# A change to a kernel

A Trainium2 kernel in Tile for eight cores. Each change is traced through the code before it is run; then its result is given, and at the end why.

## The inputs

From the reference program:

~~~python
kernel_name = 'mk_xattn_ffn_d1_seqx_r4_5dd2bf'
~~~

The reference program's inputs, by name, type and shape, before any split over the cores:

~~~text
x: bfloat16 [4, 1024, 256]
ctx_1024: bfloat16 [4, 154, 256]
L0_xattn_Wq: bfloat16 [256, 256]
L0_xattn_bq: bfloat16 [256]
L0_xattn_Wk: bfloat16 [256, 256]
L0_xattn_bk: bfloat16 [256]
L0_xattn_Wv: bfloat16 [256, 256]
L0_xattn_bv: bfloat16 [256]
L0_xattn_Wo: bfloat16 [256, 256]
L0_xattn_bo: bfloat16 [256]
L0_ffn_router_w: bfloat16 [256, 8]
L0_ffn_router_b: bfloat16 [8]
L0_ffn_expert_up: bfloat16 [8, 1024, 256]
L0_ffn_expert_down: bfloat16 [8, 256, 1024]
~~~

## The kernel

This version passes the check below.

~~~python
from concourse import bass, mybir
from concourse.replica_groups import CoreAddress, get_dma_mask_from_physical, logical_to_physical_core_id
BF = mybir.dt.bfloat16
F32 = mybir.dt.float32
F16 = mybir.dt.float16
I32 = mybir.dt.int32
U32 = mybir.dt.uint32
ACTF = mybir.ActivationFunctionType
ALU = mybir.AluOpType
AX = mybir.AxisListType
ENG = mybir.EngineType
GROUP = [list(range(8))]
T, D, H, S, E = 512, 256, 16, 154, 8
HT = 256
NS = 512
EPS = 1e-5
CORES = ("core_a", "core_b", "hbm")
def input_shard_spec():
    return {
        "x": (("core_a", "core_b"), "hbm", None),
        "ctx_1024": (("core_a", "core_b"), None, None),
        "L0_ffn_expert_up": (None, CORES, None),
        "L0_ffn_expert_down": (None, None, CORES),
    }
def kernel(tc, ins, outs):
    nc = tc.nc
    out = outs[0]
    V, A, P, G = nc.vector, nc.scalar, nc.tensor, nc.gpsimd
    with tc.sbuf_pool(name="sb", bufs=1) as sb, tc.psum_pool(name="ps", bufs=1) as ps:
        def b1(shape, dt, name):
            return ps.tile(shape, dt, tag="b1", bufs=4, name=name)
        def b2(shape, dt, name):
            return ps.tile(shape, dt, tag="b2", bufs=2, name=name)
        wall = sb.tile([128, 4, 8, 2, 512], BF, name="wall")
        obig = sb.tile([128, 8, 4, D], BF, name="obig")
        with tc.collective(replica_groups=GROUP, shared_outs=[wall[:], obig[:]], sems=7) as cc:
            with tc.manual_schedule(engines={ENG.PE, ENG.Activation, ENG.DVE, ENG.Pool, ENG.SP}):
                body(tc, nc, ins, out, V, A, P, G, sb, b1, b2, wall, obig, cc)
def body(tc, nc, ins, out, V, A, P, G, sb, b1, b2, wall, obig, cc):
    x = sb.tile([128, 4, D], BF, name="x")
    w4 = sb.tile([128, 4, 2, D], BF, name="w4")
    ctx = sb.tile([77, 2, D], BF, name="ctx")
    up = sb.tile([128, 8, D], BF, name="up")
    dn = sb.tile([128, 8, 2, 128], BF, name="dn")
    rows = sb.tile([128, 4, D], BF, name="rows")
    rw = sb.tile([128, 2, E], BF, name="rw")
    rb = sb.tile([128, E], BF, name="rb")
    ident = sb.tile([128, 128], BF, name="ident")
    ones = sb.tile([128, 128], BF, name="ones")
    avg = sb.tile([128, 128], BF, name="avg")
    m8 = sb.tile([128, 8], BF, name="m8")
    m2 = sb.tile([128, 4], BF, name="m2")
    tri = sb.tile([128, 128], BF, name="tri")
    warm = sb.tile([128, 512], BF, name="warm")
    iota = sb.tile([128, NS], F16, name="iota")
    e8 = sb.tile([128, E], F32, name="e8")
    cmin = sb.tile([1, 2, E], F32, name="cmin")
    epst = sb.tile([128, 1], F32, name="epst")
    shift = sb.tile([128, 1], F32, name="shift")
    nhalf = sb.tile([128, 2], F32, name="nhalf")
    econst = sb.tile([128, 1], F32, name="econst")
    cT = sb.tile([128, 2, S], BF, name="cT")
    ct4 = sb.tile([128, 2, 4, 32], BF, name="ct4")
    kT = sb.tile([128, 2, 160], BF, name="kT")
    va = sb.tile([128, H, 17], BF, name="va")
    vt = sb.tile([128, 4, 4, 17], BF, name="vt")
    yes = [sb.tile([128, 2, HT], BF, name="ye%d" % i) for i in range(2)]
    xgs = [sb.tile([128, 2, 768], BF, name="xg%d" % h) for h in range(2)]
    xv = ins["x"][0].rearrange("(n p) d -> p n d", p=128)
    upv = ins["L0_ffn_expert_up"].rearrange("e p d -> p e d")
    dnv = ins["L0_ffn_expert_down"].rearrange("e (p t) f -> p e t f", t=2)
    def load_w(eng, i, nm):
        eng.dma_start(out=w4[:, i], in_=ins["L0_xattn_" + nm].rearrange("(t p) d -> p t d", p=128))
    V.memset(rb[:], 0.0)
    nc.sync.dma_start(out=x[:, 0:2], in_=xv[:, 0:2])
    nc.scalar.dma_start(out=ctx[:], in_=ins["ctx_1024"][0].rearrange("(p t) d -> p t d", t=2))
    load_w(nc.scalar, 0, "Wk")
    load_w(nc.sync, 2, "Wq")
    nc.sync.dma_start(out=up[:, 0:4], in_=upv[:, 0:4])
    nc.sync.dma_start(out=dn[:, 0:4], in_=dnv[:, 0:4])
    load_w(nc.sync, 1, "Wv")
    nc.sync.dma_start(out=x[:, 2:4], in_=xv[:, 2:4])
    nc.sync.dma_start(out=up[:, 4:8], in_=upv[:, 4:8])
    nc.sync.dma_start(out=dn[:, 4:8], in_=dnv[:, 4:8])
    load_w(nc.sync, 3, "Wo")
    nc.sync.dma_start(out=rw[:], in_=ins["L0_ffn_router_w"].rearrange("(t p) e -> p t e", p=128))
    nc.sync.dma_start(out=rb[0:1], in_=ins["L0_ffn_router_b"].rearrange("(o d) -> o d", o=1))
    A.preload_act_table_set("natural_log_exp_and_others")
    V.memset(rows[:], 0.0)
    V.memset(ones[:], 1.0)
    V.memset(avg[:], 1.0 / 128)
    V.memset(warm[:], 0.0)
    V.memset(ident[:], 1.0)
    V.memset(m8[:], 1.0)
    V.memset(m2[:], 1.0)
    V.memset(tri[:], 1.0)
    V.memset(epst[:], EPS)
    V.memset(shift[:], -30.0)
    V.memset(nhalf[:], -0.5)
    V.memset(econst[:], 2.718281828459045)
    V.memset(cmin[:, 0], 1.0)
    V.memset(cmin[:, 1], 0.0)
    V.memset(kT[:], 0.0)
    V.memset(ct4[:], 0.0)
    V.memset(va[:, :, 16:17], 1.0)
    for i, nm in ((1, "bk"), (0, "bq"), (2, "bv"), (3, "bo")):
        G.dma_start(out=rows[0:1, i], in_=ins["L0_xattn_" + nm].rearrange("(o d) -> o d", o=1))
        if i == 0:
            G.affine_select(out=ident[:], in_=ident[:], compare_op=ALU.is_equal, fill=0.0, base=0,
                            pattern=[[-1, 128]], channel_multiplier=1)
    G.affine_select(out=m8[:], in_=m8[:], compare_op=ALU.is_ge, fill=0.0, base=0,
                    pattern=[[-16, 8]], channel_multiplier=1)
    G.affine_select(out=m8[:], in_=m8[:], compare_op=ALU.is_ge, fill=0.0, base=15,
                    pattern=[[16, 8]], channel_multiplier=-1)
    G.affine_select(out=m2[:], in_=m2[:], compare_op=ALU.is_ge, fill=0.0, base=0,
                    pattern=[[-32, 4]], channel_multiplier=1)
    G.affine_select(out=m2[:], in_=m2[:], compare_op=ALU.is_ge, fill=0.0, base=25,
                    pattern=[[32, 4]], channel_multiplier=-1)
    G.affine_select(out=tri[:], in_=tri[:], compare_op=ALU.is_gt, fill=0.0, base=0,
                    pattern=[[1, 128]], channel_multiplier=-1)
    G.iota(iota[:], pattern=[[1, NS]], base=0, channel_multiplier=0, allow_small_or_imprecise_dtypes=True)
    G.iota(e8[:], pattern=[[1, E]], base=0, channel_multiplier=0, allow_small_or_imprecise_dtypes=True)
    G.tensor_copy(out=vt[:, :, :, 16], in_=m2[:, None, :].to_broadcast([128, 4, 4]))
    def pads():
        for tl in xgs:
            G.memset(tl[:, :, NS:768], 0.0)
        for tl in yes:
            G.memset(tl[:], 0.0)
    wT = sb.tile([128, 4, 2, D], BF, name="wT")
    bcol = sb.tile([128, 4], F32, name="bcol")
    bob = sb.tile([128, 2, 128], BF, name="bob")
    km = sb.tile([128, 2, 8, 128], BF, name="km")
    kt = sb.tile([128, 2, 8, 32], BF, name="kt")
    xT = sb.tile([128, 4, 2, 128], BF, name="xT")
    qT = sb.tile([128, 2, T], BF, name="qT")
    x1 = sb.tile([128, 4, D], F32, name="x1")
    xb = sb.tile([128, 4, D], BF, name="xb")
    lg = sb.tile([128, 4, E], F32, name="lg")
    ob = sb.tile([128, 4, D], BF, name="ob")
    wmine = sb.tile([128, 4, 2, 512], BF, name="wmine")
    hs = [{"ks": (2 * h, 2 * h + 1), "h": h} for h in range(2)]
    def tl(h, shape, dt, nm):
        t_ = sb.tile(shape, dt, name="%s%d" % (nm, h))
        hs[h][nm] = t_
        return t_
    def weight_T(i, copy, ps=b1):
        pt = ps([128, 2, D], BF, "pt")
        for di in range(2):
            for do in range(2):
                P.transpose(pt[:, di, do * 128:(do + 1) * 128], w4[:, i, do, di * 128:(di + 1) * 128], ident[:])
        copy(out=wT[:, i], in_=pt[:])
    def bias_cols(i, dst, copy=V.tensor_copy, wide=None):
        pb = b1([128, 2], F32, "pb")
        for t in range(2):
            P.matmul(pb[:, t:t + 1], lhsT=rows[:, i, t * 128:(t + 1) * 128], rhs=ones[:, 0:1], start=True, stop=True)
        copy(out=dst, in_=pb[:, :, None].to_broadcast([128, 2, wide]) if wide else pb[:])
    def ln_stats(h, src, nm):
        st, mv = tl(h, [128, 2, 6], F32, nm + "st"), tl(h, [128, 2, 2], F32, nm)
        for i, k in enumerate(hs[h]["ks"]):
            V.bn_stats(out=st[:, i], in_=src[:, k])
        for i in range(2):
            V.bn_aggr(out=mv[:, i], in_=st[:, i])
    def rstd1(h):
        rs = tl(h, [128, 2], F32, "rs1")
        if h == 0:
            A.activation(out=rs[:], in_=hs[h]["l1"][:, :, 1], func=ACTF.Ln, bias=epst[:])
            A.activation(out=rs[:], in_=rs[:], func=ACTF.Exp, scale=-0.5)
        else:
            G.tensor_scalar(out=rs[:], in0=hs[h]["l1"][:, :, 1], scalar1=EPS, scalar2=None, op0=ALU.add)
            G.tensor_tensor(out=rs[:], in0=rs[:], in1=nhalf[:], op=ALU.pow)
    def normal(h, eng, src, dst, mv, rs):
        for i, k in enumerate(hs[h]["ks"]):
            eng.tensor_scalar(out=dst[:, k], in0=src[:, k], scalar1=mv[:, i, 0:1], scalar2=rs[:, i:i + 1],
                              op0=ALU.subtract, op1=ALU.mult)
    xn = sb.tile([128, 4, D], BF, name="xn")
    def xn_T(h, copy):
        xnT = tl(h, [128, 2, HT], BF, "xnT")
        pt = b1([128, 2, HT], BF, "pt")
        for i, k in enumerate(hs[h]["ks"]):
            for d in range(2):
                P.transpose(pt[:, d, i * 128:(i + 1) * 128], xn[:, k, d * 128:(d + 1) * 128], ident[:])
        copy(out=xnT[:], in_=pt[:])
    def q_mm(h):
        pq = hs[h]["pq"] = b1([128, 2, HT], F32, "pq")
        for t in range(2):
            for d in range(2):
                P.matmul(pq[:, t], lhsT=wT[:, 2, d, t * 128:(t + 1) * 128], rhs=hs[h]["xnT"][:, d],
                         start=d == 0, stop=d == 1)
    def q_out(h, t, act):
        qs = slice(h * HT, (h + 1) * HT)
        pq = hs[h]["pq"][:, t]
        if act:
            A.activation(out=qT[:, t, qs], in_=pq, func=ACTF.Identity, bias=bcol[:, t:t + 1])
        else:
            V.tensor_scalar(out=qT[:, t, qs], in0=pq, scalar1=bcol[:, t:t + 1], scalar2=None, op0=ALU.add)
    def mask_keys(eng, t, g):
        hsl = slice(4 * g, 4 * g + 4)
        eng.tensor_tensor(out=km[:, t, hsl], in0=kT[:, t, None, 0:128].to_broadcast([128, 4, 128]),
                          in1=m8[:, hsl, None].to_broadcast([128, 4, 128]), op=ALU.mult)
    def mask_tail(eng, t):
        eng.tensor_tensor(out=kt[:, t], in0=kT[:, t, None, 128:160].to_broadcast([128, 8, 32]),
                          in1=m8[:, :, None].to_broadcast([128, 8, 32]), op=ALU.mult)
    def chunk_T(c, copy, ps=b1):
        pt = ps([128, 2, 512], BF, "pt")
        for j in range(2):
            e = 2 * c + j
            for b in range(2):
                P.transpose(pt[:, j, b * 128:(b + 1) * 128], up[:, e, b * 128:(b + 1) * 128], ident[:])
                P.transpose(pt[:, j, 256 + b * 128:384 + b * 128], dn[:, e, b], ident[:])
        hs[0]["chunk"] = pt
        if copy:
            chunk_out(c, copy)
    def chunk_out(c, copy):
        for j in range(2) if c == 0 else (slice(0, 2),):
            copy(out=wmine[:, c, j], in_=hs[0]["chunk"][:, j])
    def chunk_send(c):
        inc = cc.remote_dma_broadcast_einops(
            wall[:, c].rearrange("p r e f -> p r (e f)"), wmine[:, c].rearrange("p e f -> p (e f)"),
            remote_sem=cc.sems[c], repeat="R p f -> S p R f")
        cc.wait_inc(cc.sems[c], inc, acquire=[wall[:, c]])
    def raw_T(h, copy):
        pt = b1([128, 2, 2, 128], BF, "pt")
        for i in range(2):
            for d in range(2):
                P.transpose(pt[:, i, d], x[:, 2 * h + i, d * 128:(d + 1) * 128], ident[:])
        copy(out=xT[:, 2 * h:2 * h + 2], in_=pt[:])
    def values():
        pv = b1([128, 2, D], F32, "pv")
        for i in range(2):
            for d in range(2):
                P.matmul(pv[:, i], lhsT=cT[:, d, 0:128] if i == 0 else ct4[:, d].rearrange("p a b -> p (a b)"),
                         rhs=wT[:, 1, d], start=d == 0, stop=False)
            P.matmul(pv[:, i], lhsT=ones[:], rhs=rows[:, 2], start=False, stop=True)
        V.tensor_copy(out=va[:, :, 0:16], in_=pv[:, 0].rearrange("p (h d) -> p h d", h=H))
        V.tensor_tensor(out=vt[:, :, :, 0:16], in0=pv[:, 1].rearrange("p (g h d) -> p g h d", g=4, h=4),
                        in1=m2[:, None, :, None].to_broadcast([128, 4, 4, 16]), op=ALU.mult)
    def score_pre(h):
        hs[h]["psc"] = b2([128, 4, HT], F32, "psc")
        return hs[h]["psc"][:, 0:2].rearrange("p a b -> p (a b)")
    def score(h, u, now=True):
        psc = hs[h].pop("psc", None) or b2([128, 4, HT], F32, "psc")
        for j in range(4):
            if u < 4:
                t = u // 2
                lhsT = km[:, t, (4 * u + j) % 8]
            else:
                t = j // 2
                lhsT = kt[:, t, 4 * (j % 2):4 * (j % 2) + 4].rearrange("p a b -> p (a b)")
            P.matmul(psc[:, j], lhsT=lhsT, rhs=qT[:, t, h * HT:(h + 1) * HT], start=True, stop=True)
        hs[h]["psc", u] = psc
        if now:
            score_exp(h, u)
    def score_exp(h, u):
        psc = hs[h]["psc", u]
        pe = sb.tile([128, 4, HT], BF, tag="pe", bufs=5, name="pe")
        A.activation(out=pe[:], in_=psc[:], func=ACTF.Exp, bias=shift[:], scale=0.25)
        hs[h]["pe", u] = pe
    def attend(h, u, pavs=None, lhs=None, tiles=(0, 1)):
        if "pav" not in hs[h]:
            hs[h]["pav"] = [b1([128, H, 17], F32, "pav%d" % k) for k in range(2)]
        for k in range(2):
            for j in range(4):
                if u < 4:
                    o, rhs = hs[h]["pav"][k][:, 4 * u + j, :], va[:, 4 * u + j, :]
                else:
                    o, rhs = hs[h]["pav"][k][:, 4 * j:4 * j + 4, :], vt[:, j]
                P.matmul(o, lhsT=hs[h]["pe", u][:, j, k * 128:(k + 1) * 128], rhs=rhs, start=u == 0 and j == 0,
                         stop=(u == 4 and j == 3), skip_group_check=True)
    def norm_sums(h, k):
        if k == 0:
            tl(h, [128, 2, H], F32, "rl")
        V.reciprocal(out=hs[h]["rl"][:, k], in_=hs[h]["pav"][k][:, :, 16])
    def sum_check(h):
        rc, ok = tl(h, [128, 2, H], F32, "rc"), tl(h, [128, 2, H], BF, "ok")
        V.tensor_scalar(out=rc[:], in0=hs[h]["rl"][:], scalar1=1e-20, scalar2=1e30, op0=ALU.max, op1=ALU.min)
        V.tensor_tensor(out=ok[:], in0=rc[:], in1=hs[h]["rl"][:], op=ALU.is_equal)
    def sum_flag(h):
        pf = b1([128, 2 * H], F32, "pf")
        P.matmul(pf[:], lhsT=ones[:], rhs=hs[h]["ok"][:].rearrange("p k h -> p (k h)"), start=True, stop=True)
        fl = tl(h, [1, 1], I32, "fl")
        with nc.allow_low_precision(reason="a count of at most 4096 is exact"):
            V.tensor_reduce(out=fl[:], in_=pf[0:1], axis=AX.X, op=ALU.add)
    def unless_safe(h, gelu):
        good = nc.values_load(hs[h]["fl"][:], engines=[ENG.PE, ENG.Activation, ENG.DVE], min_val=0,
                              max_val=256 * H, skip_runtime_bounds_check_because="a count of at most 4096 rows")
        with tc.If(good < 256 * H, preferred_fallthrough_block=False):
            if gelu:
                A.preload_act_table_set("natural_log_exp_and_others")
            for i in range(2):
                attend_max(h, i)
                post_pre(h, i)
                post_mm(h, i)
            for i in range(2):
                post_stats(h, i)
            post_aggr(h)
            A.activation(out=hs[h]["rs2"][:], in_=hs[h]["l2"][:, :, 1], func=ACTF.Ln, bias=epst[:])
            A.activation(out=hs[h]["rs2"][:], in_=hs[h]["rs2"][:], func=ACTF.Exp, scale=-0.5)
            post_copy(h, V.tensor_copy)
            if gelu:
                A.preload_act_table_set("gelu_and_others")
    def attend_max(h, i):
        tok = slice((2 * h + i) * 128, (2 * h + i + 1) * 128)
        for c in range(2):
            for g in range(2):
                pm = b1([128, 4, 128], F32, "pm")
                P.matmul(pm[:], lhsT=qT[:, c, tok], rhs=km[:, c, 4 * g:4 * g + 4], start=True, stop=True)
                A.copy(out=sm[:, 4 * g:4 * g + 4, 0:128], in_=pm[:])
            pm = b1([128, 8, 32], F32, "pm")
            P.matmul(pm[:], lhsT=qT[:, c, tok], rhs=kt[:, c], start=True, stop=True)
            A.copy(out=sm[:, :, 128:S], in_=pm[:, :, 0:26])
            V.tensor_reduce(out=mx[:], in_=sm[:], axis=AX.X, op=ALU.max)
            V.tensor_tensor(out=sm[:], in0=sm[:], in1=mx[:, :, None].to_broadcast([128, 8, S]), op=ALU.subtract)
            V.memset(et[:], 0.0)
            A.activation(out=em[:], in_=sm[:, :, 0:128], func=ACTF.Exp, scale=0.25)
            A.activation(out=et[:, :, 0:26], in_=sm[:, :, 128:S], func=ACTF.Exp, scale=0.25)
            pT = b1([128, 8, 128], BF, "pm")
            for j in range(8):
                P.transpose(pT[:, j], em[:, j], ident[:])
            V.tensor_copy(out=eT[:, 0:8], in_=pT[:])
            pT = b1([128, 2, 128], BF, "pm")
            for j in range(2):
                P.transpose(pT[:, j], et[:, 4 * j:4 * j + 4].rearrange("p a b -> p (a b)"), ident[:])
            V.tensor_copy(out=eT[:, 8:10], in_=pT[:])
            pa = b1([128, 8, 17], F32, "pm")
            for j in range(8):
                P.matmul(pa[:, j], lhsT=eT[:, j], rhs=va[:, 8 * c + j], start=j == 0, stop=False, skip_group_check=True)
            for j in range(2):
                P.matmul(pa[:, 4 * j:4 * j + 4], lhsT=eT[:, 8 + j], rhs=vt[:, 2 * c + j], start=False, stop=j == 1,
                         skip_group_check=True)
            V.reciprocal(out=mx[:], in_=pa[:, :, 16])
            V.tensor_tensor(out=hs[h]["ao"][:, i, 8 * c:8 * c + 8], in0=pa[:, :, 0:16],
                            in1=mx[:, :, None].to_broadcast([128, 8, 16]), op=ALU.mult)
        av = hs[h]["ao"][:, i].rearrange("p h d -> p (h d)")
        pT = b1([128, 2, 128], BF, "pm")
        for d in range(2):
            P.transpose(pT[:, d], av[:, d * 128:(d + 1) * 128], ident[:])
        V.tensor_copy(out=hs[h]["aT"][:, i], in_=pT[:])
    sm = sb.tile([128, 8, S], F32, name="sm")
    mx = sb.tile([128, 8], F32, name="mx")
    em = sb.tile([128, 8, 128], BF, name="em")
    et = sb.tile([128, 8, 32], BF, name="et")
    eT = sb.tile([128, 10, 128], BF, name="eT")
    def attn_out(h, k):
        if k == 0:
            tl(h, [128, 2, H, 16], BF, "ao")
        V.tensor_tensor(out=hs[h]["ao"][:, k], in0=hs[h]["pav"][k][:, :, 0:16],
                        in1=hs[h]["rl"][:, k, :, None].to_broadcast([128, H, 16]), op=ALU.mult)
    def attn_T(h, i, copy, ps=b1):
        pt = ps([128, 2, 128], BF, "pt")
        if i == 0:
            tl(h, [128, 2, 2, 128], BF, "aT")
        av = hs[h]["ao"][:, i].rearrange("p h d -> p (h d)")
        for d in range(2):
            P.transpose(pt[:, d], av[:, d * 128:(d + 1) * 128], ident[:])
        copy(out=hs[h]["aT"][:, i], in_=pt[:])
    rw2 = sb.tile([128, 2, 2, E], BF, name="rw2")
    mw2 = sb.tile([128, 3, 2, E], BF, name="mw2")
    rbb = sb.tile([128, E], F32, name="rbb")
    def split(dst, src, shape, nm):
        hi32 = sb.tile(shape, F32, name=nm)
        G.tensor_copy(out=dst[0], in_=src)
        G.tensor_copy(out=hi32[:], in_=dst[0])
        G.tensor_tensor(out=dst[1], in0=src, in1=hi32[:], op=ALU.subtract)
    def router_weights1():
        pr = b1([128, 2, E], F32, "pr")
        for d in range(2):
            P.matmul(pr[:, 0], lhsT=ones[:], rhs=rw[:, d], start=d == 0, stop=d == 1)
        P.matmul(pr[:, 1], lhsT=ones[:], rhs=rb[:], start=True, stop=True)
        rwc = sb.tile([128, 2, E], F32, name="rwc")
        for d in range(2):
            V.scalar_tensor_tensor(out=rwc[:, d], in0=pr[:, 0], scalar=-1.0 / D, in1=rw[:, d],
                                   op0=ALU.mult, op1=ALU.add)
        V.tensor_copy(out=rbb[:], in_=pr[:, 1])
        split((rw2[:, :, 0], rw2[:, :, 1]), rwc[:], [128, 2, E], "rwh")
    def router_weights2():
        pr = b1([128, 3, E], F32, "pr")
        for i in range(2):
            for o in range(2):
                for w in range(2):
                    P.matmul(pr[:, i], lhsT=w4[:, 3, o, i * 128:(i + 1) * 128], rhs=rw2[:, o, w],
                             start=o + w == 0, stop=o + w == 2)
        for o in range(2):
            for w in range(2):
                P.matmul(pr[:, 2], lhsT=bob[:, o], rhs=rw2[:, o, w], start=o + w == 0, stop=o + w == 2)
        mw = sb.tile([128, 3, E], F32, name="mw")
        A.copy(out=mw[:], in_=pr[:])
        split((mw2[:, :, 0], mw2[:, :, 1]), mw[:], [128, 3, E], "mwh")
    def post_pre(h, i):
        if ("po", i) not in hs[h]:
            if h:
                po = b1([128, 2, D], F32, "po")
                hs[h]["po", 0], hs[h]["po", 1] = po[:, 0], po[:, 1]
            else:
                hs[h]["po", i] = b1([128, D], F32, "po")[:]
        po = hs[h]["po", i]
        P.matmul(po, lhsT=ones[:], rhs=rows[:, 3], start=True, stop=False)
        P.matmul(po, lhsT=ident[:], rhs=x[:, 2 * h + i], start=False, stop=False)
    def post_mm(h, i):
        po = hs[h]["po", i]
        for d in range(2):
            P.matmul(po, lhsT=hs[h]["aT"][:, i, d], rhs=wT[:, 3, d], start=False, stop=d == 1)
    def post_stats(h, i):
        if "l2" not in hs[h]:
            tl(h, [128, 2, 6], F32, "l2st")
            tl(h, [128, 2, 2], F32, "l2")
        V.bn_stats(out=hs[h]["l2st"][:, i], in_=hs[h]["po", i])
    def post_aggr(h):
        for i in range(2):
            V.bn_aggr(out=hs[h]["l2"][:, i], in_=hs[h]["l2st"][:, i])
    def post_copy(h, copy):
        for i in range(2):
            copy(out=x1[:, 2 * h + i], in_=hs[h]["po", i])
    def post_logits(h):
        if "pl" not in hs[h]:
            hs[h]["pl"] = b1([128, 2, E], F32, "pl")
        pl = hs[h]["pl"]
        for i, k in enumerate(hs[h]["ks"]):
            ops = [(avg[:], mw2[:, 2, w]) for w in range(2)]
            ops += [(xT[:, k, d], rw2[:, d, w]) for d in range(2) for w in range(2)]
            ops += [(hs[h]["aT"][:, i, d], mw2[:, d, w]) for d in range(2) for w in range(2)]
            for n, (l, r) in enumerate(ops):
                P.matmul(pl[:, i], lhsT=l, rhs=r, start=n == 0, stop=n == len(ops) - 1)
    def rstd2(h):
        mv, ve, rs = hs[h]["l2"], tl(h, [128, 2], F32, "ve"), tl(h, [128, 2], F32, "rs2")
        V.tensor_scalar(out=ve[:], in0=mv[:, :, 1], scalar1=EPS, scalar2=None, op0=ALU.add)
        G.tensor_tensor(out=rs[:], in0=ve[:], in1=nhalf[:], op=ALU.pow)
    def normal2(h):
        if h == 0:
            normal(h, G, x1, xb, hs[h]["l2"], hs[h]["rs2"])
            return
        mv, rs, nb = hs[h]["l2"], hs[h]["rs2"], tl(h, [128, 2], F32, "nb")
        V.scalar_tensor_tensor(out=nb[:], in0=mv[:, :, 0], scalar=-1.0, in1=rs[:], op0=ALU.mult, op1=ALU.mult)
        for i, k in enumerate(hs[h]["ks"]):
            A.activation(out=xb[:, k], in_=x1[:, k], func=ACTF.Identity, bias=nb[:, i:i + 1], scale=rs[:, i:i + 1])
    def route(h):
        for i, k in enumerate(hs[h]["ks"]):
            V.scalar_tensor_tensor(out=lg[:, k], in0=hs[h]["pl"][:, i], scalar=hs[h]["rs2"][:, i:i + 1], in1=rbb[:],
                                   op0=ALU.mult, op1=ALU.add)
        srt, idx = tl(h, [128, 2, 8], F32, "srt"), tl(h, [128, 2, 8], U32, "idx")
        for i, k in enumerate(hs[h]["ks"]):
            V.max(out=srt[:, i], in_=lg[:, k])
        for i, k in enumerate(hs[h]["ks"]):
            V.max_index(out=idx[:, i], in_max=srt[:, i], in_values=lg[:, k])
        idf = tl(h, [128, 2, 2], F32, "idf")
        V.tensor_copy(out=idf[:], in_=idx[:, :, 0:2])
        cm = tl(h, [128, 2, 2, 2, E], F32, "cm")
        for w, op in enumerate((ALU.is_equal, ALU.is_gt)):
            V.tensor_tensor(out=cm[:, w], in0=e8[:, None, None, :].to_broadcast([128, 2, 2, E]),
                            in1=idf[:, :, :, None].to_broadcast([128, 2, 2, E]), op=op)
        mk = tl(h, [128, 2, 2, E], BF, "mk")
        V.tensor_tensor(out=mk[:].rearrange("p k w e -> p w k e"), in0=cm[:, :, :, 0], in1=cm[:, :, :, 1], op=ALU.add)
    def route_mm(h):
        mk = hs[h]["mk"]
        pp = hs[h]["pp"] = b1([128, 4, E], F32, "pp")
        P.matmul(pp[:, 2:4], lhsT=ones[:], rhs=mk[:, 0], start=True, stop=False)
        P.matmul(pp[:, 2:4], lhsT=ones[:], rhs=mk[:, 1], start=False, stop=True)
        for k in range(2):
            P.matmul(pp[:, k], lhsT=tri[:], rhs=mk[:, k, 0], start=True, stop=False)
            if k:
                P.matmul(pp[:, k], lhsT=ones[:], rhs=mk[:, 0, 0], start=False, stop=False)
            for k2 in range(2):
                P.matmul(pp[:, k], lhsT=ones[:], rhs=mk[:, k2, 1], start=False, stop=k2 == 1)
    def slots(h):
        pp, cm = hs[h]["pp"], hs[h]["cm"]
        cnt = tl(h, [1, 2, E], I32, "cnt")
        V.tensor_tensor(out=cnt[:], in0=pp[0:1, 2:4], in1=cmin[:], op=ALU.max)
        sp, sl = tl(h, [128, 2, 2, E], F32, "sp"), tl(h, [128, 2, 2], F32, "sl")
        V.tensor_tensor(out=sp[:], in0=cm[:, 0], in1=pp[:, 0:2, None, :].to_broadcast([128, 2, 2, E]), op=ALU.mult)
        V.tensor_reduce(out=sl[:], in_=sp[:], axis=AX.X, op=ALU.add)
    def one_hots(h, b):
        oh = tl(h, [128, 2, 2, 256], BF, "oh%d" % b)
        for k in range(2):
            for j in range(2):
                V.tensor_scalar(out=oh[:, k, j], in0=iota[:, b * 256:(b + 1) * 256],
                                scalar1=hs[h]["sl"][:, k, j:j + 1], scalar2=None, op0=ALU.is_equal)
    def fill(tile_, n):
        for _ in range(n):
            P.matmul(tile_, lhsT=warm[:, 0:128], rhs=warm[:], start=True, stop=True)
    def gather_pre(h, b, nfill=0):
        pg = hs[h]["pg", b] = b1([128, 2, 256], F32, "pg")
        fill(pg[:].rearrange("p a b -> p (a b)"), nfill)
    def one_sum(h, b):
        hs[h]["os%d" % b], oh = x[:, 2 * b:2 * b + 2], hs[h]["oh%d" % b]
        V.tensor_tensor(out=hs[h]["os%d" % b], in0=oh[:, :, 0], in1=oh[:, :, 1], op=ALU.add)
    def gather(h, b, copy):
        pg = hs[h]["pg", b]
        if "os%d" % b in hs[h]:
            sel = [(i, hs[h]["os%d" % b][:, i]) for i in range(2)]
        else:
            sel = [(i, hs[h]["oh%d" % b][:, i, j]) for i in range(2) for j in range(2)]
        for d in range(2):
            for n, (i, o) in enumerate(sel):
                P.matmul(pg[:, d], lhsT=xb[:, 2 * h + i, d * 128:(d + 1) * 128], rhs=o, start=n == 0,
                         stop=n == len(sel) - 1)
        copy(out=xgs[h][:, :, b * 256:(b + 1) * 256], in_=pg[:])
    def choice_exp(h):
        ex, srt = tl(h, [128, 2, 8], F32, "ex"), hs[h]["srt"]
        G.tensor_tensor(out=ex[:], in0=srt[:], in1=srt[:, :, 0:1].to_broadcast([128, 2, 8]), op=ALU.subtract)
        if h == 0:
            A.activation(out=ex[:], in_=ex[:], func=ACTF.Exp)
            return
        G.tensor_tensor(out=ex[:], in0=econst[:, None, :].to_broadcast([128, 2, 8]), in1=ex[:], op=ALU.pow)
    def choice_weights(h):
        ex, w1 = hs[h]["ex"], tl(h, [128, 2], F32, "w1")
        V.tensor_reduce(out=w1[:], in_=ex[:], axis=AX.X, op=ALU.add)
        V.reciprocal(out=w1[:], in_=w1[:])
        tl(h, [128, 4, HT], BF, "ow")
    def slot_sums(h, b):
        oh = hs[h]["oh%d" % b]
        for k in range(2):
            V.scalar_tensor_tensor(out=oh[:, k, 0], in0=oh[:, k, 1], scalar=hs[h]["ex"][:, k, 1:2], in1=oh[:, k, 0],
                                   op0=ALU.mult, op1=ALU.add)
    def slot_weights(h, b, copy):
        pw = b1([128, 2, HT], BF, "pw")
        for n in range(2):
            for k in range(2):
                P.transpose(pw[:, n, k * 128:(k + 1) * 128], hs[h]["oh%d" % b][:, k, 0, n * 128:(n + 1) * 128], ident[:])
        copy(out=hs[h]["ow"][:, 2 * b:2 * b + 2], in_=pw[:])
    why = "counts and offsets of at most 512 one-hot slots"
    def load4(h, w, engine, q):
        _, v = nc.values_load_multi_w_load_instructions(
            hs[h]["cnt"][:, w, 4 * q:4 * q + 4], engines=[engine], min_val=1 - w, max_val=HT * (1 + w),
            skip_runtime_bounds_check_because=why)
        return list(v)
    def shapes(h, eng, kind, key, pattern, qs=(0, 1)):
        regs = [eng.shape_register(8 * h + e) for e in range(E)]
        for q in qs:
            n = load4(h, 0, kind, q)
            eng.move_shape(regs[4 * q:4 * q + 4], [[(1, i)] + pattern for i in n])
        hs[h][key] = regs
    def sizes_pe(h):
        shapes(h, P, ENG.PE, "rp", [])
    def sizes_act(h):
        shapes(h, A, ENG.Activation, "ra", [(HT, 4)])
    def offsets_dve(h, q):
        if q == 0:
            tl(h, [128, 2, 768], BF, "yT")
            hs[h]["offv"] = []
        hs[h]["offv"] += load4(h, 1, ENG.DVE, q)
    def sizes_dve(h, q):
        shapes(h, V, ENG.DVE, "rv%d" % q, [(HT, 2)], (q,))
    def sizes_pool(h):
        hs[h]["offg"] = load4(h, 1, ENG.Pool, 0) + load4(h, 1, ENG.Pool, 1)
    def fetch(h, e, eng=G):
        if e == 0:
            hs[h]["xe", 0] = xgs[h][:, :, 0:HT]
            return
        xe = sb.tile([128, 2, HT], BF, tag="xe", bufs=4, name="xe")
        off = hs[h]["offv" if eng is V else "offg"][e]
        eng.tensor_copy(out=xe[:], in_=xgs[h][:, :, bass.ds(off, HT)])
        hs[h]["xe", e] = xe
    def up_(h, e):
        hh = sb.tile([128, 8, HT], BF, tag="hh", bufs=2, name="hh")
        hs[h]["hh", e] = hh
        rp, ra, xe = hs[h]["rp"][e], hs[h]["ra"][e], hs[h]["xe", e]
        for g in range(2):
            ph = b2([128, 4, HT], F32, "ph")
            for r in range(4):
                for d in range(2):
                    P.matmul(ph[:, r].shape_from_register(rp),
                             lhsT=wall[:, e // 2, 4 * g + r, e % 2, d * 128:(d + 1) * 128],
                             rhs=xe[:, d].shape_from_register(rp), start=d == 0, stop=d == 1)
            A.activation(out=hh[:, 4 * g:4 * g + 4].shape_from_register(ra), in_=ph[:].shape_from_register(ra),
                         func=ACTF.Gelu)
    def down_mm(h, e):
        rp, hh = hs[h]["rp"][e], hs[h]["hh", e]
        py = hs[h]["py", e] = b1([128, 2, HT], F32, "py")
        for t in range(2):
            for r in range(8):
                P.matmul(py[:, t].shape_from_register(rp),
                         lhsT=wall[:, e // 2, r, e % 2, 256 + t * 128:384 + t * 128],
                         rhs=hh[:, r].shape_from_register(rp), start=r == 0, stop=r == 7)
    def down_out(h, e):
        rv, ye, py = hs[h]["rv%d" % (e // 4)][e], yes[e % 2], hs[h]["py", e]
        V.tensor_copy(out=ye[:].shape_from_register(rv), in_=py[:].shape_from_register(rv))
        V.tensor_copy(out=hs[h]["yT"][:, :, bass.ds(hs[h]["offv"][e], HT)], in_=ye[:])
    def down_last(h, e):
        rp, hh = hs[h]["rp"][e], hs[h]["hh", e]
        for t in range(2):
            py = b1([128, HT], F32, "py%d" % t)
            P.matmul(py[:], lhsT=warm[:, 0:128], rhs=warm[:, 0:HT], start=True, stop=False, skip_group_check=True)
            for r in range(8):
                P.matmul(py[:].shape_from_register(rp),
                         lhsT=wall[:, e // 2, r, e % 2, 256 + t * 128:384 + t * 128],
                         rhs=hh[:, r].shape_from_register(rp), start=False, stop=r == 7, skip_group_check=True)
            V.tensor_copy(out=hs[h]["yT"][:, t, bass.ds(hs[h]["offv"][e], HT)], in_=py[:])
    def combine_T(h):
        ys = tl(h, [128, 4, D], BF, "ys")
        yv = ys[:].rearrange("p b (q t) -> p b t q", t=2)
        for g in range(2):
            pt = b1([128, 2, 2, 128], BF, "pt")
            for b in range(2):
                for d in range(2):
                    P.transpose(pt[:, b, d], hs[h]["yT"][:, d, (2 * g + b) * 128:(2 * g + b + 1) * 128], ident[:])
            (V.tensor_copy, A.copy)[g](out=yv[:, 2 * g:2 * g + 2], in_=pt[:])
    def combine_mm(h):
        ys = hs[h]["ys"]
        for i in range(2):
            k = 2 * h + i
            pz = b1([128, D], F32, "pz")
            for b in range(4):
                P.matmul(pz[:], lhsT=hs[h]["ow"][:, b, i * 128:(i + 1) * 128], rhs=ys[:, b], start=b == 0, stop=b == 3)
            V.scalar_tensor_tensor(out=ob[:, k], in0=pz[:], scalar=hs[h]["w1"][:, i:i + 1], in1=x1[:, k],
                                   op0=ALU.mult, op1=ALU.add)
    ov = out.rearrange("b (g k p) d -> p (b g) k d", g=2, p=128)
    def send(ks, sem):
        inc = cc.remote_dma_broadcast_einops(
            obig[:, :, ks].rearrange("p r k d -> p r (k d)"), ob[:, ks].rearrange("p k d -> p (k d)"),
            remote_sem=sem, repeat="R p f -> S p R f")
        cc.wait_inc(sem, inc, acquire=[obig[:, :, ks]])
        for k in range(ks.start, ks.stop):
            nc.sync.dma_start(out=ov[:, :, k], in_=obig[:, :, k])
    def send_root(pieces):
        def phys(arm, r):
            return logical_to_physical_core_id(arm.logical - arm.logical % 8 + r, arm.node_id_4)
        for arm in tc.SwitchCoreId([ENG.Pool, ENG.SP], n=256):
            rank, root = arm.logical % 8, phys(arm, 0)
            if rank:
                to = CoreAddress.from_physical(root)
                for k, sem in pieces:
                    cc.remote_dma(obig[:, rank, k], ob[:, k], remote_sem=sem, pid=to.pnc, routing_id=to.rid,
                                  dma_engine_mask=get_dma_mask_from_physical(phys(arm, rank), root))
            else:
                inc = sum(get_dma_mask_from_physical(phys(arm, r), root).bit_count() for r in range(1, 8))
                for k, sem in pieces:
                    nc.sync.dma_start(out=ov[:, 0, k], in_=ob[:, k])
                for k, sem in pieces:
                    cc.wait_inc(sem, inc, acquire=[obig[:, 1:8, k]])
                    nc.sync.dma_start(out=ov[:, 1:8, k], in_=obig[:, 1:8, k])
    wu = b1([128, 512], F32, "wu")
    fill(wu[:], 5)
    ln_stats(0, x, "l1")
    rstd1(0)
    pt = b1([128, 2, 2, 80], BF, "pt")
    for d in range(2):
        for t in range(2):
            P.transpose(pt[:, d, t, 0:77], ctx[:, t, d * 128:(d + 1) * 128], ident[0:77, 0:77])
    V.tensor_copy(out=cT[:].rearrange("p d (t k) -> p d t k", t=2), in_=pt[:, :, :, 0:77])
    G.tensor_copy(out=ct4[:, :, :, 0:26], in_=cT[:, :, None, 128:154].to_broadcast([128, 2, 4, 26]))
    raw_T(0, A.copy)
    weight_T(0, A.copy)
    normal(0, V, x, xn, hs[0]["l1"], hs[0]["rs1"])
    weight_T(2, V.tensor_copy)
    xn_T(0, V.tensor_copy)
    bias_cols(1, bcol[:, 2:4])
    pks = []
    for t in range(2):
        pk = b1([128, S], F32, "pk")
        pks.append(pk)
        for d in range(2):
            P.matmul(pk[:], lhsT=wT[:, 0, d, t * 128:(t + 1) * 128], rhs=cT[:, d], start=d == 0, stop=d == 1)
    V.tensor_scalar(out=kT[:, 0, 0:S], in0=pks[0][:], scalar1=bcol[:, 2:3], scalar2=None, op0=ALU.add)
    A.activation(out=kT[:, 1, 0:S], in_=pks[1][:], func=ACTF.Identity, bias=bcol[:, 3:4])
    bias_cols(0, bcol[:, 0:2])
    q_mm(0)
    mask_keys(V, 0, 0)
    q_out(0, 0, True)
    mask_keys(G, 1, 0)
    mask_keys(V, 0, 1)
    sc = score_pre(0)
    chunk_T(0, None)
    mask_keys(G, 1, 1)
    score(0, 0)
    q_out(0, 1, False)
    weight_T(1, V.tensor_copy)
    score(0, 1)
    chunk_out(0, V.tensor_copy)
    mask_tail(G, 1)
    mask_tail(G, 0)
    chunk_send(0)
    ln_stats(1, x, "l1")
    score(0, 2)
    values()
    rstd1(1)
    score(0, 3)
    router_weights1()
    score(0, 4)
    bias_cols(3, bob[:], A.copy, 128)
    chunk_T(1, V.tensor_copy)
    chunk_send(1)
    pads()
    normal(1, V, x, xn, hs[1]["l1"], hs[1]["rs1"])
    attend(0, 0)
    attend(0, 1)
    attend(0, 2)
    attend(0, 3)
    weight_T(3, A.copy, b2)
    attend(0, 4)
    xn_T(1, A.copy)
    for k in range(2):
        norm_sums(0, k)
        attn_out(0, k)
    chunk_T(2, A.copy, b2)
    chunk_send(2)
    attn_T(0, 0, V.tensor_copy, b2)
    post_pre(0, 0)
    q_mm(1)
    attn_T(0, 1, V.tensor_copy, b2)
    q_out(1, 0, True)
    q_out(1, 1, True)
    sum_check(0)
    router_weights2()
    post_mm(0, 0)
    post_stats(0, 0)
    post_pre(0, 1)
    post_mm(0, 1)
    sum_flag(0)
    post_stats(0, 1)
    post_copy(0, A.copy)
    score(1, 0, False)
    score(1, 1, False)
    post_aggr(0)
    rstd2(0)
    unless_safe(0, False)
    post_logits(0)
    score_exp(1, 0)
    normal2(0)
    score_exp(1, 1)
    attend(1, 0)
    score(1, 2)
    route(0)
    attend(1, 1)
    score(1, 3)
    route_mm(0)
    slots(0)
    one_hots(0, 0)
    score(1, 4)
    attend(1, 2)
    choice_exp(0)
    A.preload_act_table_set("gelu_and_others")
    attend(1, 3)
    sizes_act(0)
    sizes_pool(0)
    one_hots(0, 1)
    chunk_T(3, V.tensor_copy, b2)
    chunk_send(3)
    gather_pre(0, 0)
    gather(0, 0, V.tensor_copy)
    sizes_pe(0)
    gather_pre(0, 1)
    gather(0, 1, A.copy)
    offsets_dve(0, 0)
    fetch(0, 0)
    fetch(0, 1, V)
    attend(1, 4)
    for e in range(2, 5):
        fetch(0, e)
    for k in range(2):
        norm_sums(1, k)
        attn_out(1, k)
    sum_check(1)
    sizes_dve(0, 0)
    order = [(0, e) for e in range(8)] + [(1, e) for e in range(8)]
    def after(n):
        if n == 0:
            raw_T(1, A.copy)
        if n == 1:
            sum_flag(1)
            attn_T(1, 0, V.tensor_copy)
            attn_T(1, 1, V.tensor_copy)
            fetch(0, 5)
        if n == 2:
            for i in range(2):
                post_pre(1, i)
                post_mm(1, i)
            for i in range(2):
                post_stats(1, i)
            post_aggr(1)
            rstd2(1)
            post_copy(1, A.copy)
            fetch(0, 6)
            offsets_dve(0, 1)
            sizes_dve(0, 1)
        if n == 3:
            post_logits(1)
            fetch(0, 7)
            route(1)
        if n == 4:
            normal2(1)
            route_mm(1)
            slots(1)
            one_hots(1, 0)
            one_hots(1, 1)
            one_sum(1, 0)
            one_sum(1, 1)
        if n == 5:
            sizes_act(1)
            for q in range(2):
                offsets_dve(1, q)
                sizes_dve(1, q)
            choice_exp(1)
        if n == 6:
            sizes_pe(1)
            sizes_pool(1)
            gather_pre(1, 0)
            gather(1, 0, A.copy)
            gather_pre(1, 1)
            gather(1, 1, V.tensor_copy)
        if n == 7:
            for e in range(4):
                fetch(1, e)
            choice_weights(0)
            slot_sums(0, 0)
            slot_sums(0, 1)
        if n == 8:
            slot_weights(0, 0, V.tensor_copy)
            slot_weights(0, 1, A.copy)
            fetch(1, 4)
        if n == 9:
            combine_T(0)
            fetch(1, 5)
            choice_weights(1)
            slot_sums(1, 0)
            slot_sums(1, 1)
        if n == 10:
            combine_mm(0)
            send(slice(0, 2), cc.sems[4])
            fetch(1, 6)
        if n == 11:
            slot_weights(1, 0, V.tensor_copy)
            fetch(1, 7)
        if n == 12:
            slot_weights(1, 1, V.tensor_copy)
    for n in range(len(order) + 1):
        if n < len(order):
            up_(*order[n])
        if n == 3:
            unless_safe(1, True)
        if n:
            if n == len(order):
                down_last(*order[n - 1])
            else:
                down_mm(*order[n - 1])
                down_out(*order[n - 1])
        after(n)
    fill(b1([128, 512], F32, "wu")[:], 3)
    combine_T(1)
    combine_mm(1)
    send_root(((2, cc.sems[5]), (3, cc.sems[6])))
~~~

## The check

Each version is built for the chip and then run in the instruction-level simulator with its race detector on. The run must end, and the outputs must be finite and agree with the reference within bounds. A version can fail by a data race, a semaphore race, a deadlock, NaN or inf, wrong values, a read of memory that it has not written, or a refusal by the build. The simulator fills memory that was never written with NaN and refuses most reads of bytes that still belong to an earlier tile. Tile gives a tile its slot at its first write; tiles of one tag take their slots in the order in which the code first writes them, while other ready work may be reordered; a deadlock over slots is found when the kernel is built. The race detector takes semaphore waits and drains, with what follows from them, as order. Queue order serves between TensorE's matmuls and transposes, except in the row-tile case below; on another engine it does not order a compute instruction's write after an earlier compute instruction's read, whatever the distance. It also counts as data races, when nothing orders them, two engines on one PSUM bank and 32-partition quadrant, reads included; two matmuls from different row tiles of one tiling mode into one bank and quadrant; and two Pool instructions in which different Q7 cores both read or both write the same 16 partitions, the cores being counted from each operand's start partition. A wait on an engine's compute instruction covers its earlier compute instructions. Most reads of SBUF or PSUM bytes last written under another tensor's name are refused, padding included.

## Change 1, to the kernel above

~~~diff
--- before.py
+++ after.py
@@ -286,18 +286,20 @@
         with tc.If(good < 256 * H, preferred_fallthrough_block=False):
             if gelu:
                 A.preload_act_table_set("natural_log_exp_and_others")
-            for i in range(2):
-                attend_max(h, i)
-                post_pre(h, i)
-                post_mm(h, i)
-            for i in range(2):
-                post_stats(h, i)
-            post_aggr(h)
-            A.activation(out=hs[h]["rs2"][:], in_=hs[h]["l2"][:, :, 1], func=ACTF.Ln, bias=epst[:])
-            A.activation(out=hs[h]["rs2"][:], in_=hs[h]["rs2"][:], func=ACTF.Exp, scale=-0.5)
-            post_copy(h, V.tensor_copy)
-            if gelu:
+                for i in range(2):
+                    attend_max(h, i)
                 A.preload_act_table_set("gelu_and_others")
+            else:
+                for i in range(2):
+                    attend_max(h, i)
+                    post_pre(h, i)
+                    post_mm(h, i)
+                for i in range(2):
+                    post_stats(h, i)
+                post_aggr(h)
+                A.activation(out=hs[h]["rs2"][:], in_=hs[h]["l2"][:, :, 1], func=ACTF.Ln, bias=epst[:])
+                A.activation(out=hs[h]["rs2"][:], in_=hs[h]["rs2"][:], func=ACTF.Exp, scale=-0.5)
+                post_copy(h, V.tensor_copy)
     def attend_max(h, i):
         tok = slice((2 * h + i) * 128, (2 * h + i + 1) * 128)
         for c in range(2):
@@ -425,13 +427,7 @@
         V.tensor_scalar(out=ve[:], in0=mv[:, :, 1], scalar1=EPS, scalar2=None, op0=ALU.add)
         G.tensor_tensor(out=rs[:], in0=ve[:], in1=nhalf[:], op=ALU.pow)
     def normal2(h):
-        if h == 0:
-            normal(h, G, x1, xb, hs[h]["l2"], hs[h]["rs2"])
-            return
-        mv, rs, nb = hs[h]["l2"], hs[h]["rs2"], tl(h, [128, 2], F32, "nb")
-        V.scalar_tensor_tensor(out=nb[:], in0=mv[:, :, 0], scalar=-1.0, in1=rs[:], op0=ALU.mult, op1=ALU.mult)
-        for i, k in enumerate(hs[h]["ks"]):
-            A.activation(out=xb[:, k], in_=x1[:, k], func=ACTF.Identity, bias=nb[:, i:i + 1], scale=rs[:, i:i + 1])
+        normal(h, G, x1, xb, hs[h]["l2"], hs[h]["rs2"])
     def route(h):
         for i, k in enumerate(hs[h]["ks"]):
             V.scalar_tensor_tensor(out=lg[:, k], in0=hs[h]["pl"][:, i], scalar=hs[h]["rs2"][:, i:i + 1], in1=rbb[:],
@@ -728,36 +724,33 @@
     attend(1, 2)
     choice_exp(0)
     A.preload_act_table_set("gelu_and_others")
-    attend(1, 3)
     sizes_act(0)
     sizes_pool(0)
     one_hots(0, 1)
-    chunk_T(3, V.tensor_copy, b2)
-    chunk_send(3)
     gather_pre(0, 0)
     gather(0, 0, V.tensor_copy)
+    attend(1, 3)
     sizes_pe(0)
     gather_pre(0, 1)
     gather(0, 1, A.copy)
     offsets_dve(0, 0)
+    sizes_dve(0, 0)
     fetch(0, 0)
     fetch(0, 1, V)
-    attend(1, 4)
-    for e in range(2, 5):
-        fetch(0, e)
-    for k in range(2):
-        norm_sums(1, k)
-        attn_out(1, k)
-    sum_check(1)
-    sizes_dve(0, 0)
     order = [(0, e) for e in range(8)] + [(1, e) for e in range(8)]
     def after(n):
         if n == 0:
+            for e in range(2, 5):
+                fetch(0, e)
+            chunk_T(3, V.tensor_copy)
+            chunk_send(3)
+            attend(1, 4)
+            for k in range(2):
+                norm_sums(1, k)
+                attn_out(1, k)
+            sum_check(1)
             raw_T(1, A.copy)
         if n == 1:
-            sum_flag(1)
-            attn_T(1, 0, V.tensor_copy)
-            attn_T(1, 1, V.tensor_copy)
             fetch(0, 5)
         if n == 2:
             for i in range(2):
@@ -771,12 +764,12 @@
             fetch(0, 6)
             offsets_dve(0, 1)
             sizes_dve(0, 1)
+            post_logits(1)
         if n == 3:
-            post_logits(1)
             fetch(0, 7)
+            normal2(1)
             route(1)
         if n == 4:
-            normal2(1)
             route_mm(1)
             slots(1)
             one_hots(1, 0)
@@ -803,10 +796,10 @@
             slot_sums(0, 0)
             slot_sums(0, 1)
         if n == 8:
+            fetch(1, 4)
+        if n == 9:
             slot_weights(0, 0, V.tensor_copy)
             slot_weights(0, 1, A.copy)
-            fetch(1, 4)
-        if n == 9:
             combine_T(0)
             fetch(1, 5)
             choice_weights(1)
@@ -824,16 +817,20 @@
     for n in range(len(order) + 1):
         if n < len(order):
             up_(*order[n])
-        if n == 3:
-            unless_safe(1, True)
+        if n == 2:
+            sum_flag(1)
+            attn_T(1, 0, V.tensor_copy)
+            attn_T(1, 1, V.tensor_copy)
         if n:
             if n == len(order):
                 down_last(*order[n - 1])
             else:
                 down_mm(*order[n - 1])
+                if n == 2:
+                    unless_safe(1, True)
                 down_out(*order[n - 1])
         after(n)
-    fill(b1([128, 512], F32, "wu")[:], 3)
+    fill(b1([128, 512], F32, "wu")[:], 2)
     combine_T(1)
     combine_mm(1)
     send_root(((2, cc.sems[5]), (3, cc.sems[6])))
~~~

### Trace

1. The diff, in order.
 - `unless_safe`: for `gelu` (h=1) the If body keeps only the two table loads and two `attend_max`; the other arm (h=0) keeps the old body. Touches `ao`, `aT`, `sm`, `em`, `et`, `eT`, b1 tiles `pm`.
 - `normal2`: h=1 now runs on Pool, `x1` to `xb`; tile `nb` goes.
 - Pre-loop: `attend(1,3)` moves behind `gather(0,0)`; `chunk_T(3)`, its send, `attend(1,4)`, `fetch(0,2..4)`, norms and `sum_check(1)` leave; `sizes_dve(0,0)` comes earlier.
 - `after(0)`: receives those; `chunk_T(3)` now takes tag b1 instead of b2.
 - `after(1)`: loses `sum_flag(1)` and both `attn_T(1,..)`.
 - `after(2)` gains `post_logits(1)`; `after(3)` gains `normal2(1)`.
 - `slot_weights(0,*)` moves from `after(8)` to `after(9)`.
 - Main loop: at n=2, `sum_flag(1)` and `attn_T(1,*)` sit before `down_mm(0,1)`, and `unless_safe(1)` between `down_mm(0,1)` and `down_out(0,1)`.
 - Final `fill` count 3 to 2.

2. The dropped recomputation. Does h=1's fallback still reach the output? Before, the If at n=3 came after `post_stats`, `rstd2` and `post_copy` of `after(2)`, so it had to redo them. Now the If is at n=2, ahead of `after(2)`. `attend_max` ends with `V.tensor_copy(out=hs[h]["aT"][:, i], in_=pT[:])`, and `post_mm(1,i)` and `post_logits(1)` read `aT` in `after(2)`. So `po`, `l2`, `rs2` and `x1` are formed from the corrected `aT`. Nothing else consumes `aT` or `ao` of h=1 earlier except `attn_T`, which precedes the If. Closed.

3. Names the If needs. `fl` is made by `sum_flag(1)` at n=2 just before; `ao` by `attn_out(1,0)` and `aT` by `attn_T(1,0)`, all traced earlier. `rl` and `ok` come from `after(0)`. The body uses only P, A and V, which match `engines=[ENG.PE, ENG.Activation, ENG.DVE]`. No name is missing.

4. Activation tables. The If loads the exp set, runs Exp and copies, and loads gelu again. On Activation the Gelus of `up_(0,2)` are issued before it and those of `up_(0,3)` after, so each meets its own set. Before the loop, the last Exps are `score(1,4)` and `choice_exp(0)`, both issued before `A.preload_act_table_set("gelu_and_others")`. Moving `attend(1,3)` moves only TensorE work. h=1's exponent in `choice_exp` is Pool `pow`.

5. Slots of b1 (4) up to the loop. `attend(1,0)` opens `pav0` and `pav1`, now held until `attn_out(1,1)` in `after(0)`. Two slots remain.
 - `pl` of h=0 ends with `route(0)`, `pp` with `slots(0)`: 2+2 at most.
 - `pg` b=0 ends with the V copy, `pg` b=1 with the A copy: 2+2 at most.
 - `after(0)`: chunk `pt` follows, then `raw_T` `pt`.
 Could PE wait for ever for a slot here? The chunk's slot needs `pp` or `pg` back; those readers are on V and A ahead of anything that waits for the chunk. `raw_T` takes the other one. `down_mm(0,0)` then needs one of chunk `pt`, `raw_T`'s `pt` or `pav`: V copies the chunk after `fetch(0,1,V)`, and the norm operations need only `attend(1,4)`, already ahead in PE's stream. No cycle.

6. n=2. `pf`, `pt`, `pt`, `py(0,1)` take four slots; their predecessors are `pav0`, `pav1`, the chunk, `raw_T` and `py(0,0)`, all with readers earlier on V or A. Inside the If, `py(0,1)` stays held, as V reads it only in `down_out`. `pf` and both `pt` have V readers before the If, so three slots serve `pm`, `pT` and `pa`, each read soon after it is written. Is a PSUM tile held across an If a new kind of thing? At `unless_safe(0)`, `psc` of `score(1,0,False)` is written by PE before and read by A after, so the shape is the same. No engine needs `down_out(0,1)` to get through the block.

7. n=2 to n=4 in b1: `po` (freed by A's `post_copy`), `pl` (held to `route(1)` in `after(3)`), `py(0,2)`: three. `post_logits(1)` reads `xT` from `raw_T(1)` in `after(0)`, `mw2`, `rw2`, and `aT`: all written. `pp` at n=4 follows `pl`'s release.

8. n=9: `py(1,0)` is read by `down_out` first, then two `pw` and two `pt` of `combine_T`, each with a copy on V or A. `ow` is created in `choice_weights(0)` at n=7, and `combine_mm(0)` at n=10 reads it after both copies. Closes.

9. Bank use of the chunk. `[128, 2, 512]` BF is 2048 B per partition, exactly one bank; transposes write 128-element runs, even and 4-byte aligned. `pav` accumulates in its own two banks, so no clearing of bits by these transposes reaches it. The Trainium skill's PSUM page puts the clearing at one 2 KiB bank per quadrant, so `pav`'s group survives the interposed `pg`, `ph` and chunk writes.

10. b2 and SBUF rings. b2: `psc(1,4)` is read by its Exp before `up_(0,0)` takes `ph`; the chunk leaving b2 only frees it. `pe` has 5 buffers and h=1 holds exactly u=0..4. `xe` (4): `fetch(0,1..4)` fill all; `fetch(0,5)` in `after(1)` follows `up_(0,1)`, 6 follows `up_(0,2)`, 7 follows `up_(0,3)`. `hh` (2): `up_(0,2)` needs `hh(0,0)`, read by `down_mm(0,0)` at n=1.

11. Can `up_(0,1)` starve? Its `xe` comes from V before the loop; `fetch(0,2)` sits in `after(0)`, before `up_(0,2)`. `rv0` exists for `down_out(0,0..3)`; `rv1` and the second offsets come in `after(2)`, before e=4.

12. Chunk 3's send. `wmine[:, 3]` is written by V, then sent with `cc.sems[3]`, used nowhere else. `wall[:, 3]` is first read by `up_(0,6)` at n=6, after `wait_inc(..., acquire=[wall[:, c]])`. Across cores: each send needs own PE past `up_(0,0)`, which needs chunk 0 from all, sent long before. No core needs chunk 3 to send chunk 3.

13. `normal2(1)` on Pool. Operands `x1`, `xb`, `l2`, `rs2` are all SBUF, so no PSUM operand reaches Pool; it is the same instruction form as h=0. `x1` is written by A in `after(2)`, `rs2` by Pool `pow` in `after(2)`; all start at partition 0, so each core keeps its own 16 partitions. `xb[:, 2:4]` is first read by `gather(1,0)` at n=6. Arithmetic is (x−m)·r in place of x·r−m·r, within rounding.

14. `one_sum` overwrites `x` at n=4; the last reads of `x` are `raw_T(1)` in `after(0)` and `post_pre(1)` in `after(2)`; the If no longer reads it. The final `fill` writes a tile that nobody reads. Registers: at the new If DVE has loaded four offsets, against eight before.

15. Weighing: no fault found. The riskiest new access is `py(0,1)` held over the If with `aT` rewritten inside; step 6's slot count and `post_mm(1, i)` coming only in `after(2)` close it. The forecast is that the version passes.

Verdict before the run: it passes the check (chance of passing: 89 in 100).

### Result

The version deadlocked.

~~~text
concourse.bass_interp.DeadlockException: Deadlock detected!
Tile pm_1142 (needed by I-1140, BassTileConditionalBlock from kernel.py::286) is waiting for a slot of tag 'b1' of pool 'ps' (bufs=4); only 1 of that tag's slots is held (by py_1118), but this control-flow block can't start until as many are free as its body uses.
If the tiles on a line above must be live at the same time, raise bufs= for their tag or give some of them another tag.
Core 0, ins I-1315, InstTensorCopy from kernel.py::571 deadlocked waiting for instruction I-1140, BassTileConditionalBlock from kernel.py::286 to start in instruction I-1315
Core 0, ins I-1316, InstTensorCopy from kernel.py::572 deadlocked waiting for instruction I-1315, InstTensorCopy from kernel.py::571 to complete in instruction I-1316
Core 0, ins I-1318, InstMatmult from kernel.py::398 deadlocked waiting for instruction I-1140, BassTileConditionalBlock from kernel.py::286 to start in instruction I-1318
Core 0, ins I-1318, InstMatmult from kernel.py::398 deadlocked waiting for instruction I-1311, InstMatmult from kernel.py::338 to start in instruction I-1318
Core 0, ins I-1319, InstMatmult from kernel.py::399 deadlocked waiting for instruction I-1318, InstMatmult from kernel.py::398 to start in instruction I-1319
Core 0, ins I-1319, InstMatmult from kernel.py::399 deadlocked waiting for instruction I-1311, InstMatmult from kernel.py::338 to start in instruction I-1319
Core 0, ins I-1320, InstMatmult from kernel.py::403 deadlocked waiting for instruction I-1227, InstTensorCopy from kernel.py::339 to complete in instruction I-1320
Core 0, ins I-1320, InstMatmult from kernel.py::403 deadlocked waiting for instruction I-1319, InstMatmult from kernel.py::399 to start in instruction I-1320
Core 0, ins I-1320, InstMatmult from kernel.py::403 deadlocked waiting for instruction I-1311, InstMatmult from kernel.py::338 to start in instruction I-1320
Core 0, ins I-1321, InstMatmult from kernel.py::403 deadlocked waiting for instructi
~~~

## Why change 1 failed

Another version passed the same check. Against the failing version:

~~~diff
--- before.py
+++ after.py
@@ -284,14 +284,15 @@
         good = nc.values_load(hs[h]["fl"][:], engines=[ENG.PE, ENG.Activation, ENG.DVE], min_val=0,
                               max_val=256 * H, skip_runtime_bounds_check_because="a count of at most 4096 rows")
         with tc.If(good < 256 * H, preferred_fallthrough_block=False):
+            pms = b1([128, 512], F32, "pm"), b1([128, 8, 128], BF, "pmT")
             if gelu:
                 A.preload_act_table_set("natural_log_exp_and_others")
                 for i in range(2):
-                    attend_max(h, i)
+                    attend_max(h, i, *pms)
                 A.preload_act_table_set("gelu_and_others")
             else:
                 for i in range(2):
-                    attend_max(h, i)
+                    attend_max(h, i, *pms)
                     post_pre(h, i)
                     post_mm(h, i)
                 for i in range(2):
@@ -300,30 +301,28 @@
                 A.activation(out=hs[h]["rs2"][:], in_=hs[h]["l2"][:, :, 1], func=ACTF.Ln, bias=epst[:])
                 A.activation(out=hs[h]["rs2"][:], in_=hs[h]["rs2"][:], func=ACTF.Exp, scale=-0.5)
                 post_copy(h, V.tensor_copy)
-    def attend_max(h, i):
+    def attend_max(h, i, pmf, pT):
         tok = slice((2 * h + i) * 128, (2 * h + i + 1) * 128)
         for c in range(2):
             for g in range(2):
-                pm = b1([128, 4, 128], F32, "pm")
-                P.matmul(pm[:], lhsT=qT[:, c, tok], rhs=km[:, c, 4 * g:4 * g + 4], start=True, stop=True)
-                A.copy(out=sm[:, 4 * g:4 * g + 4, 0:128], in_=pm[:])
-            pm = b1([128, 8, 32], F32, "pm")
-            P.matmul(pm[:], lhsT=qT[:, c, tok], rhs=kt[:, c], start=True, stop=True)
+                pm = pmf[:].rearrange("p (a b) -> p a b", a=4)
+                P.matmul(pm, lhsT=qT[:, c, tok], rhs=km[:, c, 4 * g:4 * g + 4], start=True, stop=True)
+                A.copy(out=sm[:, 4 * g:4 * g + 4, 0:128], in_=pm)
+            pm = pmf[:, 0:256].rearrange("p (a b) -> p a b", a=8)
+            P.matmul(pm, lhsT=qT[:, c, tok], rhs=kt[:, c], start=True, stop=True)
             A.copy(out=sm[:, :, 128:S], in_=pm[:, :, 0:26])
             V.tensor_reduce(out=mx[:], in_=sm[:], axis=AX.X, op=ALU.max)
             V.tensor_tensor(out=sm[:], in0=sm[:], in1=mx[:, :, None].to_broadcast([128, 8, S]), op=ALU.subtract)
             V.memset(et[:], 0.0)
             A.activation(out=em[:], in_=sm[:, :, 0:128], func=ACTF.Exp, scale=0.25)
             A.activation(out=et[:, :, 0:26], in_=sm[:, :, 128:S], func=ACTF.Exp, scale=0.25)
-            pT = b1([128, 8, 128], BF, "pm")
             for j in range(8):
                 P.transpose(pT[:, j], em[:, j], ident[:])
             V.tensor_copy(out=eT[:, 0:8], in_=pT[:])
-            pT = b1([128, 2, 128], BF, "pm")
             for j in range(2):
                 P.transpose(pT[:, j], et[:, 4 * j:4 * j + 4].rearrange("p a b -> p (a b)"), ident[:])
-            V.tensor_copy(out=eT[:, 8:10], in_=pT[:])
-            pa = b1([128, 8, 17], F32, "pm")
+            V.tensor_copy(out=eT[:, 8:10], in_=pT[:, 0:2])
+            pa = pmf[:, 0:136].rearrange("p (a b) -> p a b", a=8)
             for j in range(8):
                 P.matmul(pa[:, j], lhsT=eT[:, j], rhs=va[:, 8 * c + j], start=j == 0, stop=False, skip_group_check=True)
             for j in range(2):
@@ -333,10 +332,9 @@
             V.tensor_tensor(out=hs[h]["ao"][:, i, 8 * c:8 * c + 8], in0=pa[:, :, 0:16],
                             in1=mx[:, :, None].to_broadcast([128, 8, 16]), op=ALU.mult)
         av = hs[h]["ao"][:, i].rearrange("p h d -> p (h d)")
-        pT = b1([128, 2, 128], BF, "pm")
         for d in range(2):
             P.transpose(pT[:, d], av[:, d * 128:(d + 1) * 128], ident[:])
-        V.tensor_copy(out=hs[h]["aT"][:, i], in_=pT[:])
+        V.tensor_copy(out=hs[h]["aT"][:, i], in_=pT[:, 0:2])
     sm = sb.tile([128, 8, S], F32, name="sm")
     mx = sb.tile([128, 8], F32, name="mx")
     em = sb.tile([128, 8, 128], BF, name="em")
~~~

The message states the deciding rule: a control-flow block "can't start until as many are free as its body uses". At n=2 the change puts `unless_safe(1, True)` between `down_mm(*order[n - 1])` and `down_out(*order[n - 1])`. `down_mm(0, 1)` has then written `py`, which holds one of the four b1 slots. Its only reader, the first `V.tensor_copy` of `down_out`, comes after the If on DVE.

Each `attend_max` opens 13 b1 tiles: six in each of two `c` trips, plus the last `pT`. The gelu body therefore opens 26. Three slots were free and the block still could not start, so the build wanted all four. The circle is: the block I-1140 waits for `py_1118` to release its slot, and the copy I-1315 (likely that first copy) waits for I-1140 to start.

The repair opens `pms = b1([128, 512], F32, "pm"), b1([128, 8, 128], BF, "pmT")` once and passes both to `attend_max`, which reuses them as `pm`, `pT` and `pa`. The body then needs two slots, and two plus `py` is three of four. This removes the circular wait rather than silencing the check. The kernel before the change had `unless_safe(1, True)` at n=3 before `down_mm(0, 2)`, after `down_out(0, 1)` had read its `py`.

On a chip. The build stops while the instructions are being ordered, so no program exists and nothing reaches a chip.

The trace in hindsight. Step 6 went wrong. It saw that "`py(0,1)` stays held, as V reads it only in `down_out`", then assumed that "three slots serve `pm`, `pT` and `pa`, each read soon after it is written". That recycles slots tile by tile inside the block, whereas the whole block had to find its slots before starting. Its last sentence, "No engine needs `down_out(0,1)` to get through the block", is the false claim that hid the circle.

The comparison with `psc` of `score(1,0,False)` does not carry over: `psc` has tag b2, and the If body opens no b2 tile. `py` shares b1 with every `pm`, `pT` and `pa`. Counting the `b1(` calls in `attend_max` against `bufs=4`, with `py`'s reader after the block, would have raised the doubt.

In `unless_safe(0, False)` the `po` tiles are also live in b1, but that body uses them itself; how the build counts such tiles is not printed. Step 15 repeats step 6's error.

To carry over. When a conditional block is moved between a tile's write and its later read on an engine that the block uses, count the slots of that tile's tag that the whole body needs and check that they are free beside the held tile before the block starts.
